# A change to a kernel

A Trainium2 kernel in raw Bass. Each change is traced through the code before it is run; then its result is given, and at the end why.

## The inputs

From the reference program:

~~~python
kernel_name = 'mk_seq_postln_d1_jaxref_r8_ce12b5'
_drawn_inputs = setup_inputs
def setup_inputs(seed: int=0):
    np.random.seed(seed)
    _w = jnp.asarray
    def _L0_attn_setup():
        import jax, jax.numpy as jnp
        import numpy as np
        LN_EPS = 1e-05
        DENOM_EPS = 1e-06
        NUM_HEADS = 16
        def _layer_norm(x, gamma, beta):
            mu = jnp.mean(x, axis=-1, keepdims=True)
            var = jnp.mean(jnp.square(x - mu), axis=-1, keepdims=True)
            return (x - mu) * jax.lax.rsqrt(var + LN_EPS) * gamma + beta
        key = jax.random.key(seed)
        k1, k2, k3 = jax.random.split(key, 3)
        B, L, D = (4, 512, 128)
        x = jax.random.normal(k1, (B, L, D), dtype=jnp.float32)
        gamma = jnp.ones((D,), dtype=jnp.float32)
        beta = jnp.zeros((D,), dtype=jnp.float32)
        Wqkv = jax.random.normal(k2, (D, 3 * D), dtype=jnp.float32) / np.sqrt(D)
        Wout = jax.random.normal(k3, (D, D), dtype=jnp.float32) / np.sqrt(D)
        return {'x': x, 'gamma': gamma, 'beta': beta, 'Wqkv': Wqkv, 'Wout': Wout}
    _L0_attn_in = _L0_attn_setup()
    def _L0_ffn_setup():
        import jax, jax.numpy as jnp
        import numpy as np
        B, S, D, E, F = (2, 256, 128, 14, 256)
        key = jax.random.key(seed)
        k = jax.random.split(key, 4)
        h = jax.random.normal(k[0], (B, S, D), dtype=jnp.float32)
        router_w = jax.random.normal(k[1], (D, E), dtype=jnp.float32) * 0.02
        w1 = jax.random.uniform(k[2], (E, D, F), dtype=jnp.float32, minval=-1.0, maxval=1.0) * float(np.sqrt(6.0 / D))
        w2 = jax.random.uniform(k[3], (E, F, D), dtype=jnp.float32, minval=-1.0, maxval=1.0) * float(np.sqrt(6.0 / F))
        b1 = jnp.zeros((E, F), dtype=jnp.float32)
        b2 = jnp.zeros((E, D), dtype=jnp.float32)
        return {'h': h, 'router_w': router_w, 'w1': w1, 'b1': b1, 'w2': w2, 'b2': b2}
    _L0_ffn_in = _L0_ffn_setup()
    _d = {'L0_attn_x': _L0_attn_in['x'], 'L0_attn_gamma': _L0_attn_in['gamma'], 'L0_attn_beta': _L0_attn_in['beta'], 'L0_attn_Wqkv': _L0_attn_in['Wqkv'], 'L0_attn_Wout': _L0_attn_in['Wout'], 'L0_ffn_router_w': _L0_ffn_in['router_w'], 'L0_ffn_w1': _L0_ffn_in['w1'], 'L0_ffn_b1': _L0_ffn_in['b1'], 'L0_ffn_w2': _L0_ffn_in['w2'], 'L0_ffn_b2': _L0_ffn_in['b2']}
    _x0 = _d['L0_attn_x']
    _d['L0_attn_x'] = jax.random.normal(jax.random.fold_in(jax.random.key(seed), 1), (2, 1024, 128), dtype=_x0.dtype)
    del _x0
    return _d
def setup_inputs(seed=0):
    import zlib
    import numpy as np
    out = dict(_drawn_inputs(seed))
    spreads = {'L0_attn_gamma': (1.0, 0.6),
     'L0_attn_beta': (0.0, 0.1),
     'L0_ffn_b1': (0.0, 0.784),
     'L0_ffn_b2': (0.0, 0.769)}
    factors = {}
    for name, (base, spread) in spreads.items():
        noise = np.random.default_rng([zlib.crc32(name.encode()), seed]).standard_normal(out[name].shape)
        drawn = base * np.exp(spread * noise) if base else spread * noise
        out[name] = jnp.asarray(drawn.astype(out[name].dtype))
    for name, factor in factors.items():
        out[name] = (out[name] * factor).astype(out[name].dtype)
    return out
~~~

## The kernel

This version passes the check below.

~~~python
from contextlib import ExitStack
import concourse.bass as bass
from concourse import mybir
F32 = mybir.dt.float32
BF16 = mybir.dt.bfloat16
F16 = mybir.dt.float16
I32 = mybir.dt.int32
ALU = mybir.AluOpType
ACT = mybir.ActivationFunctionType
AX = mybir.AxisListType.X
P = 128
D = 128
H, HD = 16, 8
E, F = 14, 256
B, S = 2, 1024
NT = B * S // P
C = 4
NC = NT // C
CB = NC // B
JB = S // P
FC = F // P
ROW = D + 1
WB = F + FC
LN_EPS = 1e-5
DENOM_EPS = 1e-6
U = 4
NP = NT + E - 1
TE = NT + 1
GROUPS = [(0, 4), (4, 8), (8, 12), (12, 14), (14, 15), (15, 16)]
KNOWN = "count() gives the number of experts that begin at or before a step, at most E - 1"
def done_after(j):
    return j - (E - 1) if 0 <= j - (E - 1) < NT else None
def group_of(t):
    return [start <= t < end for start, end in GROUPS].index(True)
def applied_at(j):
    first = [end - 1 + (E - 1) + 1 for start, end in GROUPS]
    return [t for t in range(NT) if first[group_of(t)] + (t - GROUPS[group_of(t)][0]) // 2 == j]
def build(nc, x, gamma, beta, wqkv, wout, router_w, w1, b1, w2, b2, out):
    with ExitStack() as ctx:
        def sb(name, shape, dt=F32):
            return ctx.enter_context(nc.sbuf_tensor(name, shape, dt))
        def ps(name, shape):
            return ctx.enter_context(nc.psum_tensor(name, shape, F32))
        def sem(name):
            return ctx.enter_context(nc.semaphore(name))
        x1_rows = nc.dram_tensor("x1_rows", [B * S, ROW], F32, kind="Internal").ap()
        out_rows = out.rearrange("b s d -> (b s) d")
        ident = sb("ident", [P, P])
        before = sb("before", [P, P], BF16)
        ones = sb("ones", [P, P], BF16)
        head_mask = sb("head_mask", [P, H])
        prio_i = sb("prio_i", [P, E], I32)
        prio = sb("prio", [P, E])
        step_i = sb("step_i", [P, E], I32)
        step_e = sb("step_e", [P, E])
        far = sb("far", [P, E])
        slot_i = sb("slot_i", [P, NT], I32)
        slot_no = sb("slot_no", [P, NT])
        col_i = sb("col_i", [P, P], I32)
        col_no = sb("col_no", [P, P], BF16)
        token_i = sb("token_i", [P, NT], I32)
        token_no = sb("token_no", [P, NT])
        wqkv_sb = sb("wqkv_sb", [P, 3 * D])
        wout_sb = sb("wout_sb", [P, D])
        rw_sb = sb("rw_sb", [P, E])
        vec_rows = sb("vec_rows", [E * FC + 2, P])
        vec_cols = sb("vec_cols", [P, E * FC + 2])
        w1_sb = sb("w1_sb", [P, E, WB])
        w2_sb = sb("w2_sb", [P, E, FC, D])
        b2_rows = sb("b2_rows", [E, D])
        b2_rest = sb("b2_rest", [E, 2, D])
        b2_part = sb("b2_part", [E, 3, D], BF16)
        b2_k = sb("b2_k", [P, E * D], BF16)
        x_sb = sb("x_sb", [P, NT, D])
        stats = sb("stats", [P, NT, 6])
        mv = sb("mv", [P, NT, 2])
        stats2 = sb("stats2", [P, NT, 6])
        mv2 = sb("mv2", [P, NT, 2])
        ve = sb("ve", [P, NT])
        ve2 = sb("ve2", [P, NT])
        rstd = sb("rstd", [P, NT])
        shift = sb("shift", [P, NT])
        rstd2 = sb("rstd2", [P, NT])
        exponent = sb("exponent", [P, C])
        xn = sb("xn", [P, NT, D])
        xn_t = sb("xn_t", [P, NT, P])
        q_exp = sb("q_exp", [P, NT * P])
        q_pos = sb("q_pos", [P, NT * P])
        q_t = sb("q_t", [P, NT, P])
        k_parts = sb("k_parts", [P, 2 * NT, D])
        k_exp, k_pos = k_parts[:, 0:NT, :], k_parts[:, NT:2 * NT, :]
        k_sb = sb("k_sb", [P, NT, D])
        v_sb = sb("v_sb", [P, NT, D + 1])
        kv_h = sb("kv_h", [P, B, D + H])
        den = sb("den", [P, C, H])
        rden = sb("rden", [P, C, H])
        att = sb("att", [P, NT, D])
        att_t = sb("att_t", [P, NT, P])
        pre = sb("pre", [P, NT, D])
        rows = sb("rows", [P, NT, ROW])
        x1_t = sb("x1_t", [P, NT, P])
        top = sb("top", [P, NT])
        is_top = sb("is_top", [P, C, E])
        ranked = sb("ranked", [P, C, E])
        first = sb("first", [P, NT])
        chosen = sb("chosen", [P, NT, E], BF16)
        lower = sb("lower", [P, NT, E], BF16)
        below = sb("below", [P, NT, E])
        e_exp = sb("e_exp", [P, NT, E])
        e_sum = sb("e_sum", [P, NT])
        place_m = sb("place_m", [P, NT, E])
        place_i = sb("place_i", [P, NT], I32)
        tile_i = sb("tile_i", [P, NT], I32)
        spot = sb("spot", [P, NT])
        in_tile = sb("in_tile", [P, NT, NT])
        ids = sb("ids", [P, NT, NT], F16)
        at_spot = sb("at_spot", [P, NT, P], BF16)
        source = sb("source", [P, NT], I32)
        begin_i = sb("begin_i", [P, E], I32)
        btile_i = sb("btile_i", [P, E], I32)
        begun = sb("begun", [P, E])
        count = sb("count", [P, 1])
        step_row = sb("step_row", [1, 32], I32)
        after_b = sb("after_b", [P, NT, E + 1])
        owner = sb("owner", [P, NT, E])
        share = sb("share", [P, NT, E])
        acc = sb("acc", [P, NT, ROW])
        xs_t = sb("xs_t", [P, NT, P])
        w1_cur = sb("w1_cur", [P, U, WB])
        hid = sb("hid", [P, U, FC, P])
        res = k_parts[:, 0:NT, :]
        st3 = sb("st3", [P, NT, 6])
        mv3 = sb("mv3", [P, NT, 2])
        ve3 = sb("ve3", [P, NT])
        rstd3 = sb("rstd3", [P, NT])
        ps_t = ps("ps_t", [P, C, P])
        ps_q = ps("ps_q", [P, C * P])
        ps_kv = ps("ps_kv", [P, C, 2 * D])
        ps_acc = ps("ps_acc", [P, 512])
        ps_num = ps("ps_num", [P, 2, 512])
        ps_o = ps("ps_o", [P, C, P])
        ps_kvh = ps_acc[:, 0:D + 1]
        ps_vec = ps_acc[:, 0:E * FC + 2]
        num_v = ps_num[:, :, 0:2 * (D + H)].rearrange("p b (i n) -> p b i n", i=2)
        def ps_lg(c):
            bank = ps_kv[:, 0, :] if c % 2 else ps_q
            return bank[:, 0:C * E].rearrange("p (i e) -> p i e", e=E)
        ps_rank = ps_acc[:, 0:TE * E].rearrange("p (t e) -> p t e", e=E)
        ps_src = ps_o[:, 0, 0:NT]
        ps_row = ps_t[0:1, 1, 0:32]
        ps_xt = [ps_t[:, 0, :], ps_q[:, 0:P]]
        ps_h = [ps_kv[:, 0, :].rearrange("p (c n) -> p c n", c=FC), ps_kv[:, 2, :].rearrange("p (c n) -> p c n", c=FC)]
        ps_y = [ps_num[:, 0, 0:D], ps_num[:, 1, 0:D]]
        x_in = [sem(f"x_in{c}") for c in range(NC)]
        vec_in, wqkv_in, wout_in, rw_in = sem("vec_in"), sem("wqkv_in"), sem("wout_in"), sem("rw_in")
        w1_in, w2_in, b2_in, b2k_in = sem("w1_in"), sem("w2_in"), sem("b2_in"), sem("b2k_in")
        pool_c = sem("pool_c")
        v_ones = sem("v_ones")
        vec_ps, vec_ok, b1_ok = sem("vec_ps"), sem("vec_ok"), sem("b1_ok")
        consts_ok = sem("consts_ok")
        b2_split, b2k_zero = sem("b2_split"), sem("b2k_zero")
        dve_s = sem("dve_s")
        ve_ok, rstd_ok = sem("ve_ok"), sem("rstd_ok")
        ve2_ok, rstd2_ok = sem("ve2_ok"), sem("rstd2_ok")
        ve3_ok, rstd3_ok = sem("ve3_ok"), sem("rstd3_ok")
        shift_ok = sem("shift_ok")
        xn_ok = sem("xn_ok")
        xt_ps, xt_ok = sem("xt_ps"), sem("xt_ok")
        q_ps, kv_ps = sem("q_ps"), sem("kv_ps")
        q_act, k_act, v_ok = sem("q_act"), sem("k_act"), sem("v_ok")
        q_ok, k_ok = sem("q_ok"), sem("k_ok")
        kvh_ps, kvh_ok = sem("kvh_ps"), sem("kvh_ok")
        num_ps, att_ok = sem("num_ps"), sem("att_ok")
        at_ps, at_ok = sem("at_ps"), sem("at_ok")
        wo_ps, pre_ok = sem("wo_ps"), sem("pre_ok")
        x1_ok, x1t_ps, x1t_ok = sem("x1_ok"), sem("x1t_ps"), sem("x1t_ok")
        lg_ps, chosen_ok, lower_ok = sem("lg_ps"), sem("chosen_ok"), sem("lower_ok")
        below_ok, eexp_ok = sem("below_ok"), sem("eexp_ok")
        weight_ok = sem("weight_ok")
        rk_ps, ids_ok, spot_ok = sem("rk_ps"), sem("ids_ok"), sem("spot_ok")
        src_ps, source_ok = sem("src_ps"), sem("source_ok")
        count_ok, row_ps, steps_ok = sem("count_ok"), sem("row_ps"), sem("steps_ok")
        x1_out = sem("x1_out")
        acc_in = [sem(f"acc_in{t}") for t in range(NT)]
        share_ok = sem("share_ok")
        px_ps, px_ok = sem("px_ps"), sem("px_ok")
        h_ps, hid_ok, y_ps, y_free = sem("h_ps"), sem("hid_ok"), sem("y_ps"), sem("y_free")
        y_ok, st3_ok, mv3_ok = sem("y_ok"), sem("st3_ok"), sem("mv3_ok")
        w1_cur_in = [sem(f"w1_cur_in{k}") for k in range(U)]
        out_in = sem("out_in")
        block = ctx.enter_context(nc.Block())
        N_CONSTS = 7
        (P_IDENT0, P_IDENT, P_BEF0, P_BEFORE, P_ONES, P_HM0, P_HM1, P_HEAD, P_PRIO, P_STEP, P_SLOT, P_COL,
         P_TOKENS, P_EXPONENT) = range(1, 15)
        def experts(engine):
            return nc.values_load_multi_w_load_instructions(step_row[0:1, 0:NP], engines=[engine.engine],
                                                            min_val=0, max_val=E - 1,
                                                            skip_runtime_bounds_check_because=KNOWN)[1]
        def tile_of(j, e):
            return nc.s_assert_within(j - e[j], max(0, j - (E - 1)), min(j, NT - 1),
                                      skip_runtime_bounds_check_because=KNOWN)
        @block.sync
        def _(sp):
            def load_x(c):
                b, h = c // CB, c % CB
                src = x[b].rearrange("(p j) d -> p j d", j=JB)[:, C * h:C * h + C, :]
                sp.dma_start(x_sb[:, C * c:C * c + C, :], src).then_inc(x_in[c], 16)
            load_x(0)
            load_x(1)
            load_x(2)
            load_x(3)
            sp.dma_start(wout_sb[:], wout).then_inc(wout_in, 16)
            sp.dma_start(rw_sb[:], router_w).then_inc(rw_in, 16)
            sp.dma_start(w1_sb[:, :, 0:F], w1.rearrange("e d f -> d e f")).then_inc(w1_in, 16)
            sp.dma_start(w2_sb[:], w2.rearrange("e (c f) d -> f e c d", f=P)).then_inc(w2_in, 16)
            sp.wait_ge(b2_split, 1)
            sp.wait_ge(b2k_zero, 1)
            for i in range(3):
                sp.dma_start(b2_k[i:i + 1, :], b2_part[:, i, :]).then_inc(b2k_in, 16)
            def store_x1(c):
                b, h = c // CB, c % CB
                sp.wait_ge(x1_ok, c + 1)
                sp.wait_ge(weight_ok, c + 1)
                dst = x1_rows.rearrange("(b p j) d -> b p j d", b=B, j=JB)[b][:, C * h:C * h + C, :]
                sp.dma_start(dst, rows[:, C * c:C * c + C, :]).then_inc(x1_out, 16)
            def load_w1(j):
                if j >= U:
                    sp.wait_ge(hid_ok, 2 * (j - U) + 2)
                sp.dma_start(w1_cur[:, j % U, :],
                             w1_sb[:, bass.ds(e[j], 1), :].rearrange("p a n -> p (a n)")).then_inc(w1_cur_in[j % U], 16)
            for c in range(NC):
                store_x1(c)
            sp.wait_ge(w1_in, 16)
            sp.wait_ge(b1_ok, 1)
            sp.wait_ge(steps_ok, 1)
            e = experts(sp)
            for j in range(NP):
                load_w1(j)
            sp.wait_ge(out_in, 16 * NT)
        @block.gpsimd
        def _(pool):
            pool.memset(ident[:], 0.0).then_inc(pool_c, 1)
            pool.wait_ge(pool_c, P_IDENT0)
            pool.affine_select(out=ident[:], in_=ident[:], compare_op=ALU.not_equal, fill=1.0, base=0,
                               pattern=[[-1, P]], channel_multiplier=1).then_inc(pool_c, 1)
            pool.memset(before[:], 1.0).then_inc(pool_c, 1)
            pool.wait_ge(pool_c, P_BEF0)
            pool.affine_select(out=before[:], in_=before[:], compare_op=ALU.is_gt, fill=0.0, base=0,
                               pattern=[[1, P]], channel_multiplier=-1).then_inc(pool_c, 1)
            pool.memset(ones[:], 1.0).then_inc(pool_c, 1)
            pool.memset(head_mask[:], 1.0).then_inc(pool_c, 1)
            pool.wait_ge(pool_c, P_HM0)
            pool.affine_select(out=head_mask[:], in_=head_mask[:], compare_op=ALU.is_ge, fill=0.0, base=0,
                               pattern=[[-HD, H]], channel_multiplier=1).then_inc(pool_c, 1)
            pool.wait_ge(pool_c, P_HM1)
            pool.affine_select(out=head_mask[:], in_=head_mask[:], compare_op=ALU.is_ge, fill=0.0, base=HD - 1,
                               pattern=[[HD, H]], channel_multiplier=-1).then_inc(pool_c, 1)
            pool.iota(prio_i[:], pattern=[[-1, E]], base=E, channel_multiplier=0).then_inc(pool_c, 1)
            pool.iota(step_i[:], pattern=[[-1, E]], base=0, channel_multiplier=1).then_inc(pool_c, 1)
            pool.iota(slot_i[:], pattern=[[P, NT]], base=0, channel_multiplier=1).then_inc(pool_c, 1)
            pool.iota(col_i[:], pattern=[[1, P]], base=0, channel_multiplier=0).then_inc(pool_c, 1)
            for b in range(B):
                t = pool.iota(token_i[:, b * JB:(b + 1) * JB], pattern=[[1, JB]], base=b * S, channel_multiplier=JB)
            t.then_inc(pool_c, 1)
            pool.memset(v_sb[:, :, D:D + 1], 1.0).then_inc(v_ones, 1)
            pool.memset(exponent[:], -0.5).then_inc(pool_c, 1)
            def power(out_, in_, done):
                pool.tensor_tensor(out_, in_, exponent[:, 0:in_.shape[1]], ALU.pow).then_inc(done, 1)
            def rstd_1(c):
                pool.wait_ge(ve_ok, c + 1)
                power(rstd[:, C * c:C * c + C], ve[:, C * c:C * c + C], rstd_ok)
            def rstd_2(c):
                pool.wait_ge(ve2_ok, c + 1)
                power(rstd2[:, C * c:C * c + C], ve2[:, C * c:C * c + C], rstd2_ok)
            def norm1(c):
                pool.wait_ge(x_in[c], 16)
                pool.wait_ge(shift_ok, c)
                for t in range(C * c, C * c + C):
                    pool.tensor_scalar(xn[:, t, :], x_sb[:, t, :], rstd[:, t:t + 1], shift[:, t:t + 1],
                                       ALU.mult, ALU.add).then_inc(xn_ok, 1)
            pool.wait_ge(pool_c, P_EXPONENT)
            rstd_1(0)
            rstd_1(1)
            norm1(1)
            rstd_1(2)
            norm1(2)
            rstd_1(3)
            norm1(3)
            rstd_2(0)
            rstd_2(1)
            rstd_2(2)
            rstd_2(3)
            last_token = pool.to_reg(B * S - 1)
            pool.wait_ge(x1_out, 16 * NC)
            pool.wait_ge(source_ok, 1)
            for t in range(NT):
                pool.indirect_dma_start(acc[:, t, :], None, x1_rows,
                                        bass.IndirectOffsetOnAxis(ap=source[:, t:t + 1], axis=0),
                                        bounds_check=last_token, oob_is_err=False).then_inc(acc_in[t], 16)
            stored = 0
            for j in range(NP + 3):
                for g, (start, end) in enumerate(GROUPS):
                    if done_after(j) == end - 1:
                        pool.wait_ge(ve3_ok, g + 1)
                        power(rstd3[:, start:end], ve3[:, start:end], rstd3_ok)
                for t in applied_at(j):
                    stored += 1
                    pool.wait_ge(y_ok, stored)
                    pool.indirect_dma_start(out_rows, bass.IndirectOffsetOnAxis(ap=source[:, t:t + 1], axis=0),
                                            res[:, t, :], None, bounds_check=last_token,
                                            oob_is_err=False).then_inc(out_in, 16)
        @block.scalar
        def _(act):
            act.dma_start(vec_rows[0:E * FC, :], b1.rearrange("e (c f) -> (e c) f", c=FC)).then_inc(vec_in, 16)
            act.dma_start(vec_rows[E * FC:E * FC + 1, :], gamma.rearrange("(a d) -> a d", a=1)).then_inc(vec_in, 16)
            act.dma_start(vec_rows[E * FC + 1:E * FC + 2, :], beta.rearrange("(a d) -> a d", a=1)).then_inc(vec_in, 16)
            act.dma_start(wqkv_sb[:], wqkv).then_inc(wqkv_in, 16)
            act.dma_start(b2_rows[:], b2).then_inc(b2_in, 16)
            def xt(c):
                act.wait_ge(xt_ps, c + 1)
                act.activation(xn_t[:, C * c:C * c + C, :], ps_t[:], ACT.Identity, bias=vec_cols[:, E * FC + 1:E * FC + 2],
                               scale=vec_cols[:, E * FC:E * FC + 1]).then_inc(xt_ok, 1)
            def q(c):
                act.wait_ge(q_ps, c + 1)
                act.activation(q_exp[:, c * C * P:(c + 1) * C * P], ps_q[:], ACT.Exp).then_inc(q_act, 1)
                act.activation(q_pos[:, c * C * P:(c + 1) * C * P], ps_q[:], ACT.Relu).then_inc(q_act, 1)
            def kv(c):
                act.wait_ge(kv_ps, c + 1)
                act.activation(k_exp[:, C * c:C * c + C, :], ps_kv[:, :, 0:D], ACT.Exp).then_inc(k_act, 1)
                act.activation(k_pos[:, C * c:C * c + C, :], ps_kv[:, :, 0:D], ACT.Relu).then_inc(k_act, 1)
                act.copy(v_sb[:, C * c:C * c + C, 0:D], ps_kv[:, :, D:2 * D]).then_inc(v_ok, 1)
            def at(c):
                act.wait_ge(at_ps, c + 1)
                act.copy(att_t[:, C * c:C * c + C, :], ps_o[:]).then_inc(at_ok, 1)
            def x1t(c):
                act.wait_ge(x1t_ps, c + 1)
                act.copy(x1_t[:, C * c:C * c + C, :], ps_t[:]).then_inc(x1t_ok, 1)
            def eexp(c):
                act.wait_ge(below_ok, c + 1)
                act.activation(e_exp[:, C * c:C * c + C, :], below[:, C * c:C * c + C, :], ACT.Exp).then_inc(eexp_ok, 1)
            act.preload_act_table(ACT.Exp)
            act.wait_ge(vec_ok, 1)
            xt(0)
            xt(1)
            q(0)
            kv(0)
            xt(2)
            q(1)
            kv(1)
            xt(3)
            q(2)
            at(0)
            kv(2)
            at(1)
            q(3)
            kv(3)
            x1t(0)
            x1t(1)
            eexp(0)
            at(2)
            eexp(1)
            at(3)
            x1t(2)
            x1t(3)
            eexp(2)
            eexp(3)
            def tile_t(t):
                act.wait_ge(px_ps, t + 1)
                act.copy(xs_t[:, t, :], ps_xt[t % 2]).then_inc(px_ok, 1)
            def gelu(j, k):
                act.wait_ge(h_ps, j + 1)
                for c in range(FC):
                    act.activation(hid[:, k, c, :], ps_h[j % 2][:, c, :], ACT.Gelu,
                                   bias=w1_cur[:, k, F + c:F + c + 1]).then_inc(hid_ok, 1)
            act.preload_act_table(ACT.Gelu)
            tile_t(0)
            tile_t(1)
            gelu(0, 0)
            for j in range(NP - 1):
                if j + 2 < NT:
                    tile_t(j + 2)
                gelu(j + 1, (j + 1) % U)
        @block.vector
        def _(dve):
            links = [0]
            def link(ins):
                links[0] += 1
                ins.then_inc(dve_s, 1)
                dve.wait_ge(dve_s, links[0])
            def step(ins):
                links[0] += 1
                ins.then_inc(dve_s, 1)
                return links[0]
            def after(n):
                dve.wait_ge(dve_s, n)
            dve.wait_ge(pool_c, P_TOKENS)
            dve.tensor_copy(prio[:], prio_i[:]).then_inc(consts_ok, 1)
            dve.tensor_copy(slot_no[:], slot_i[:]).then_inc(consts_ok, 1)
            dve.tensor_copy(col_no[:], col_i[:]).then_inc(consts_ok, 1)
            dve.tensor_copy(token_no[:], token_i[:]).then_inc(consts_ok, 1)
            dve.tensor_scalar(far[:], step_i[:], float(NT - 1), float(4 * NT), ALU.is_ge,
                              ALU.mult).then_inc(consts_ok, 1)
            dve.memset(after_b[:, :, E:E + 1], 0.0).then_inc(consts_ok, 1)
            dve.wait_ge(consts_ok, N_CONSTS - 1)
            dve.tensor_tensor(step_e[:], far[:], step_i[:], ALU.add).then_inc(consts_ok, 1)
            def stats1(c):
                dve.wait_ge(x_in[c], 16)
                ts = range(C * c, C * c + C)
                for t in ts:
                    last = dve.bn_stats(stats[:, t, :], x_sb[:, t, :])
                link(last)
                for t in ts:
                    last = dve.bn_aggr(mv[:, t, :], stats[:, t, :])
                link(last)
                dve.tensor_scalar(ve[:, C * c:C * c + C], mv[:, C * c:C * c + C, 1], LN_EPS, None,
                                  ALU.add).then_inc(ve_ok, 1)
            def shift1(c):
                o = slice(C * c, C * c + C)
                dve.wait_ge(rstd_ok, c + 1)
                dve.scalar_tensor_tensor(out=shift[:, o], in0=mv[:, o, 0], scalar=-1.0, in1=rstd[:, o],
                                         op0=ALU.mult, op1=ALU.mult).then_inc(shift_ok, 1)
            stats1(0)
            stats1(1)
            dve.wait_ge(rstd_ok, 1)
            for t in range(C):
                dve.tensor_scalar(xn[:, t, :], x_sb[:, t, :], mv[:, t, 0:1], rstd[:, t:t + 1],
                                  ALU.subtract, ALU.mult).then_inc(xn_ok, 1)
            shift1(1)
            dve.wait_ge(vec_ps, 1)
            dve.tensor_copy(vec_cols[:], ps_vec).then_inc(vec_ok, 1)
            stats1(2)
            dve.wait_ge(b2_in, 16)
            link(dve.tensor_copy(b2_part[:, 0, :], b2_rows[:]))
            link(dve.tensor_tensor(b2_rest[:, 0, :], b2_rows[:], b2_part[:, 0, :], ALU.subtract))
            link(dve.tensor_copy(b2_part[:, 1, :], b2_rest[:, 0, :]))
            link(dve.tensor_tensor(b2_rest[:, 1, :], b2_rest[:, 0, :], b2_part[:, 1, :], ALU.subtract))
            dve.tensor_copy(b2_part[:, 2, :], b2_rest[:, 1, :]).then_inc(b2_split, 1)
            dve.memset(b2_k[:].bitcast(I32), 0).then_inc(b2k_zero, 1)
            def elu_q(c):
                o = slice(c * C * P, (c + 1) * C * P)
                dve.wait_ge(q_act, 2 * c + 2)
                dve.scalar_tensor_tensor(out=q_t[:, C * c:C * c + C, :].rearrange("p i n -> p (i n)"), in0=q_exp[:, o],
                                         scalar=1.0, in1=q_pos[:, o], op0=ALU.min, op1=ALU.add).then_inc(q_ok, 1)
            def elu_k(c):
                o = slice(C * c, C * c + C)
                dve.wait_ge(k_act, 2 * c + 2)
                dve.scalar_tensor_tensor(out=k_sb[:, o, :], in0=k_exp[:, o, :], scalar=1.0, in1=k_pos[:, o, :],
                                         op0=ALU.min, op1=ALU.add).then_inc(k_ok, 1)
            def heads(b):
                dve.wait_ge(kvh_ps, b + 1)
                dve.wait_ge(pool_c, P_HEAD)
                dve.tensor_tensor(kv_h[:, b, 0:D].rearrange("p (h e) -> p h e", e=HD),
                                  ps_kvh[:, 0:D].rearrange("p (h e) -> p h e", e=HD),
                                  head_mask[:].unsqueeze(2).to_broadcast([P, H, HD]), ALU.mult).then_inc(kvh_ok, 1)
                dve.tensor_scalar(kv_h[:, b, D:D + H], head_mask[:], ps_kvh[:, D:D + 1], None,
                                  ALU.mult).then_inc(kvh_ok, 1)
            def divide(c):
                dve.wait_ge(num_ps, c + 1)
                link(dve.tensor_scalar(den[:].rearrange("p (b i) h -> p b i h", b=2), num_v[:, :, :, D:D + H],
                                       DENOM_EPS, None, ALU.add))
                link(dve.reciprocal(rden[:], den[:]))
                for b in range(2):
                    t = C * c + 2 * b
                    dve.tensor_tensor(att[:, t:t + 2, :].rearrange("p i (h e) -> p i h e", e=HD),
                                      num_v[:, b, :, 0:D].rearrange("p i (h e) -> p i h e", e=HD),
                                      rden[:, 2 * b:2 * b + 2, :].unsqueeze(3).to_broadcast([P, 2, H, HD]),
                                      ALU.mult).then_inc(att_ok, 1)
            def stats2_(c):
                ts = range(C * c, C * c + C)
                dve.wait_ge(wo_ps, c + 1)
                dve.scalar_tensor_tensor(out=pre[:, C * c:C * c + C, :], in0=x_sb[:, C * c:C * c + C, :], scalar=2.0,
                                         in1=ps_o[:], op0=ALU.mult, op1=ALU.add).then_inc(pre_ok, 1)
                dve.wait_ge(pre_ok, c + 1)
                for t in ts:
                    last = dve.bn_stats(stats2[:, t, :], pre[:, t, :])
                link(last)
                for t in ts:
                    last = dve.bn_aggr(mv2[:, t, :], stats2[:, t, :])
                link(last)
                dve.tensor_scalar(ve2[:, C * c:C * c + C], mv2[:, C * c:C * c + C, 1], LN_EPS, None,
                                  ALU.add).then_inc(ve2_ok, 1)
            def x1(c):
                dve.wait_ge(rstd2_ok, c + 1)
                for t in range(C * c, C * c + C):
                    last = dve.tensor_scalar(rows[:, t, 0:D], pre[:, t, :], mv2[:, t, 0:1], rstd2[:, t:t + 1],
                                             ALU.subtract, ALU.mult)
                last.then_inc(x1_ok, 1)
            def route(c):
                o = slice(C * c, C * c + C)
                lg = ps_lg(c)
                prio_b = prio[:].unsqueeze(1).to_broadcast([P, C, E])
                top_b = top[:, o].unsqueeze(2).to_broadcast([P, C, E])
                dve.wait_ge(lg_ps, c + 1)
                link(dve.tensor_reduce(top[:, o], lg, AX, ALU.max))
                link(dve.tensor_tensor(is_top[:], lg, top_b, ALU.is_equal))
                link(dve.tensor_tensor(ranked[:], is_top[:], prio_b, ALU.mult))
                link(dve.tensor_reduce(first[:, o], ranked[:], AX, ALU.max))
                first_b = first[:, o].unsqueeze(2).to_broadcast([P, C, E])
                dve.tensor_tensor(lower[:, o, :], first_b, prio_b, ALU.is_gt).then_inc(lower_ok, 1)
                dve.tensor_tensor(chosen[:, o, :], prio_b, first_b, ALU.is_equal).then_inc(chosen_ok, 1)
                dve.tensor_tensor(below[:, o, :], lg, top_b, ALU.subtract).then_inc(below_ok, 1)
            def weigh(c):
                o = slice(C * c, C * c + C)
                dve.wait_ge(eexp_ok, c + 1)
                link(dve.tensor_reduce(e_sum[:, o], e_exp[:, o, :], AX, ALU.add))
                dve.reciprocal(rows[:, o, D], e_sum[:, o]).then_inc(weight_ok, 1)
            def place():
                dve.wait_ge(rk_ps, NC)
                link(dve.tensor_tensor(place_m[:], ps_rank[:, 0:NT, :], chosen[:], ALU.mult))
                with nc.allow_low_precision(reason="places are whole numbers below 2**24"):
                    link(dve.tensor_reduce(place_i[:], place_m[:], AX, ALU.add))
                link(dve.tensor_scalar(tile_i[:], place_i[:], 7, None, ALU.logical_shift_right))
                dve.scalar_tensor_tensor(out=spot[:], in0=tile_i[:], scalar=float(-P), in1=place_i[:],
                                         op0=ALU.mult, op1=ALU.add)
                link(dve.tensor_tensor(in_tile[:], col_i[:, 0:NT].unsqueeze(1).to_broadcast([P, NT, NT]),
                                       tile_i[:].unsqueeze(2).to_broadcast([P, NT, NT]), ALU.is_equal))
                dve.tensor_tensor(ids[:], in_tile[:], token_no[:].unsqueeze(2).to_broadcast([P, NT, NT]),
                                  ALU.mult).then_inc(ids_ok, 1)
                for t in range(NT):
                    dve.tensor_scalar(at_spot[:, t, :], col_no[:], spot[:, t:t + 1], None,
                                      ALU.is_equal).then_inc(spot_ok, 1)
            def steps():
                link(dve.tensor_copy(begin_i[:], ps_rank[:, NT, :]))
                link(dve.tensor_scalar(btile_i[:], begin_i[:], 7, None, ALU.logical_shift_right))
                link(dve.tensor_tensor(begun[:, 1:E], btile_i[:, 1:E], step_e[:, 1:E], ALU.is_le))
                dve.tensor_reduce(count[:], begun[:, 1:E], AX, ALU.add).then_inc(count_ok, 1)
            def sources():
                dve.wait_ge(src_ps, 1)
                dve.tensor_copy(source[:], ps_src).then_inc(source_ok, 1)
            def owned():
                link(dve.tensor_tensor(after_b[:, :, 0:E], begin_i[:].unsqueeze(1).to_broadcast([P, NT, E]),
                                       slot_no[:].unsqueeze(2).to_broadcast([P, NT, E]), ALU.is_le))
                link(dve.tensor_tensor(owner[:], after_b[:, :, 0:E], after_b[:, :, 1:E + 1], ALU.subtract))
            shift1(2)
            stats1(3)
            elu_q(0)
            shift1(3)
            elu_k(0)
            elu_q(1)
            elu_k(1)
            dve.wait_ge(consts_ok, N_CONSTS)
            heads(0)
            divide(0)
            elu_q(2)
            divide(1)
            stats2_(0)
            elu_k(2)
            elu_q(3)
            x1(0)
            stats2_(1)
            elu_k(3)
            x1(1)
            route(0)
            heads(1)
            weigh(0)
            divide(2)
            route(1)
            divide(3)
            stats2_(2)
            weigh(1)
            stats2_(3)
            x1(2)
            dve.wait_ge(w1_in, 16)
            dve.tensor_copy(w1_sb[:, :, F:WB],
                            vec_cols[:, 0:E * FC].rearrange("p (e c) -> p e c", c=FC)).then_inc(b1_ok, 1)
            x1(3)
            route(2)
            weigh(2)
            route(3)
            weigh(3)
            place()
            steps()
            sources()
            dve.wait_ge(row_ps, 1)
            dve.tensor_copy(step_row[:], ps_row).then_inc(steps_ok, 1)
            owned()
            dve.wait_ge(steps_ok, 1)
            e = experts(dve)
            def weighted(t):
                dve.wait_ge(acc_in[t], 16)
                dve.tensor_scalar(share[:, t, :], owner[:, t, :], acc[:, t, D:D + 1], None,
                                  ALU.mult).then_inc(share_ok, 1)
            def add(j):
                tile = acc[:, bass.ds(tile_of(j, e), 1), 0:D].rearrange("p a d -> p (a d)")
                dve.wait_ge(share_ok, min(j, NT - 1) + 1)
                dve.wait_ge(y_ps, j + 1)
                if j:
                    dve.wait_ge(y_free, j)
                dve.scalar_tensor_tensor(out=tile, in0=ps_y[j % 2],
                                         scalar=share[:].rearrange("p t e -> p (t e)")[:, bass.ds(tile_of(j, e) * E + e[j], 1)],
                                         in1=tile, op0=ALU.mult, op1=ALU.add).then_inc(y_free, 1)
            def apply(t):
                dve.wait_ge(rstd3_ok, group_of(t) + 1)
                dve.tensor_scalar(res[:, t, :], acc[:, t, 0:D], mv3[:, t, 0:1], rstd3[:, t:t + 1],
                                  ALU.subtract, ALU.mult).then_inc(y_ok, 1)
            for j in range(NP + 3):
                if j < NT:
                    weighted(j)
                if j < NP:
                    add(j)
                t = done_after(j)
                if t is not None:
                    dve.wait_ge(y_free, j + 1)
                    dve.bn_stats(st3[:, t, :], acc[:, t, 0:D]).then_inc(st3_ok, 1)
                for a in applied_at(j):
                    apply(a)
                if t is not None:
                    dve.wait_ge(st3_ok, t + 1)
                    dve.bn_aggr(mv3[:, t, :], st3[:, t, :]).then_inc(mv3_ok, 1)
                for start, end in GROUPS:
                    if t == end - 1:
                        dve.wait_ge(mv3_ok, end)
                        dve.tensor_scalar(ve3[:, start:end], mv3[:, start:end, 1], LN_EPS, None,
                                          ALU.add).then_inc(ve3_ok, 1)
        @block.tensor
        def _(pe):
            def mm(o, l, r, start=True, stop=True):
                return pe.matmul(o, l, r, start=start, stop=stop)
            def tr_x(c):
                pe.wait_ge(xn_ok, C * c + C)
                if c:
                    pe.wait_ge(xt_ok, c)
                for i in range(C):
                    last = pe.transpose(ps_t[:, i, :], xn[:, C * c + i, :], ident[:])
                last.then_inc(xt_ps, 1)
            def proj_q(c):
                pe.wait_ge(xt_ok, c + 1)
                if c:
                    pe.wait_ge(q_act, 2 * c)
                mm(ps_q[:], wqkv_sb[:, 0:D], xn_t[:, C * c:C * c + C, :].rearrange("p i n -> p (i n)")).then_inc(q_ps, 1)
            def proj_kv(c):
                if c:
                    pe.wait_ge(v_ok, c)
                    pe.wait_ge(k_act, 2 * c)
                for i in range(C):
                    last = mm(ps_kv[:, i, :], xn_t[:, C * c + i, :], wqkv_sb[:, D:3 * D])
                last.then_inc(kv_ps, 1)
            def sum_kv(c):
                if c == CB:
                    pe.wait_ge(kvh_ok, 2)
                pe.wait_ge(k_ok, c + 1)
                pe.wait_ge(v_ok, c + 1)
                for t in range(C * c, C * c + C):
                    last = mm(ps_kvh, k_sb[:, t, :], v_sb[:, t, :], t % JB == 0, t % JB == JB - 1)
                if c % CB == CB - 1:
                    last.then_inc(kvh_ps, 1)
            def num(c):
                pe.wait_ge(kvh_ok, 2 * (c // CB) + 2)
                pe.wait_ge(q_ok, c + 1)
                if c:
                    pe.wait_ge(att_ok, 2 * c)
                for i in range(C):
                    last = mm(num_v[:, i // 2, i % 2, :], q_t[:, C * c + i, :], kv_h[:, c // CB, :])
                last.then_inc(num_ps, 1)
            def tr_att(c):
                pe.wait_ge(att_ok, 2 * c + 2)
                if c:
                    pe.wait_ge(pre_ok, c)
                for i in range(C):
                    last = pe.transpose(ps_o[:, i, :], att[:, C * c + i, :], ident[:])
                last.then_inc(at_ps, 1)
            def proj_out(c):
                pe.wait_ge(at_ok, c + 1)
                for i in range(C):
                    last = mm(ps_o[:, i, :], att_t[:, C * c + i, :], wout_sb[:])
                last.then_inc(wo_ps, 1)
            def tr_x1(c):
                pe.wait_ge(x1_ok, c + 1)
                pe.wait_ge(xt_ok, NC)
                if c:
                    pe.wait_ge(x1t_ok, c)
                for i in range(C):
                    last = pe.transpose(ps_t[:, i, :], rows[:, C * c + i, 0:D], ident[:])
                last.then_inc(x1t_ps, 1)
            def logits(c):
                pe.wait_ge(x1t_ok, c + 1)
                if c == 0:
                    pe.wait_ge(q_act, 2 * NC)
                elif c == 1:
                    pe.wait_ge(k_act, 2 * NC)
                    pe.wait_ge(v_ok, NC)
                else:
                    pe.wait_ge(below_ok, c - 1)
                for i in range(C):
                    last = mm(ps_lg(c)[:, i, :], x1_t[:, C * c + i, :], rw_sb[:])
                last.then_inc(lg_ps, 1)
            def ranks(c):
                pe.wait_ge(lower_ok, c + 1)
                pe.wait_ge(chosen_ok, c + 1)
                if c == 0:
                    pe.wait_ge(kvh_ok, 2 * B)
                for t in range(C * c, C * c + C):
                    mm(ps_rank, ones[:], lower[:, t:t + 1, :].to_broadcast([P, TE, E]), t == 0, False)
                    if t + 1 < NT:
                        mm(ps_rank[:, t + 1:NT, :], ones[:], chosen[:, t:t + 1, :].to_broadcast([P, NT - 1 - t, E]),
                           False, False)
                mm(ps_rank[:, C * c:C * c + C, :], before[:], chosen[:, C * c:C * c + C, :],
                   False, c == NC - 1).then_inc(rk_ps, 1)
            def invert():
                pe.wait_ge(ids_ok, 1)
                pe.wait_ge(pre_ok, NC)
                for t in range(NT):
                    pe.wait_ge(spot_ok, t + 1)
                    last = mm(ps_src, at_spot[:, t, :], ids[:, t, :], t == 0, t == NT - 1)
                last.then_inc(src_ps, 1)
            pe.wait_ge(pool_c, P_IDENT)
            pe.wait_ge(vec_in, 48)
            pe.transpose(ps_vec, vec_rows[:], ident[0:E * FC + 2, 0:E * FC + 2]).then_inc(vec_ps, 1)
            tr_x(0)
            tr_x(1)
            pe.wait_ge(wqkv_in, 16)
            proj_q(0)
            proj_kv(0)
            tr_x(2)
            proj_q(1)
            proj_kv(1)
            pe.wait_ge(v_ones, 1)
            pe.wait_ge(vec_ok, 1)
            sum_kv(0)
            tr_x(3)
            proj_q(2)
            sum_kv(1)
            num(0)
            proj_kv(2)
            tr_att(0)
            num(1)
            pe.wait_ge(wout_in, 16)
            proj_out(0)
            proj_q(3)
            tr_att(1)
            proj_kv(3)
            proj_out(1)
            sum_kv(2)
            tr_x1(0)
            pe.wait_ge(rw_in, 16)
            logits(0)
            tr_x1(1)
            sum_kv(3)
            num(2)
            pe.wait_ge(pool_c, P_ONES)
            pe.wait_ge(consts_ok, N_CONSTS)
            ranks(0)
            logits(1)
            tr_att(2)
            num(3)
            proj_out(2)
            ranks(1)
            tr_att(3)
            proj_out(3)
            tr_x1(2)
            logits(2)
            tr_x1(3)
            ranks(2)
            logits(3)
            ranks(3)
            invert()
            pe.wait_ge(count_ok, 1)
            pe.wait_ge(x1t_ok, NC)
            mm(ps_row, count[:], ident[:, 0:32]).then_inc(row_ps, 1)
            def turn(t):
                pe.wait_ge(acc_in[t], 16)
                if t >= 2:
                    pe.wait_ge(px_ok, t - 1)
                pe.transpose(ps_xt[t % 2], acc[:, t, 0:D], ident[:]).then_inc(px_ps, 1)
            def hidden(j):
                pe.wait_ge(px_ok, min(j, NT - 1) + 1)
                pe.wait_ge(w1_cur_in[j % U], 16 * (j // U) + 16)
                tile = xs_t[:, bass.ds(tile_of(j, e), 1), :].rearrange("p a n -> p (a n)")
                for c in range(FC):
                    last = mm(ps_h[j % 2][:, c, :], w1_cur[:, j % U, c * P:(c + 1) * P], tile)
                last.then_inc(h_ps, 1)
            def output(j):
                pe.wait_ge(hid_ok, 2 * j + 2)
                if j >= 2:
                    pe.wait_ge(y_free, j - 1)
                for c in range(FC):
                    mm(ps_y[j % 2], hid[:, j % U, c, :], w2_sb[:, bass.ds(e[j], 1), c, :].rearrange("p a n -> p (a n)"),
                       c == 0, False)
                mm(ps_y[j % 2], ones[:], b2_k[:, bass.ds(e[j] * D, D)], False, True).then_inc(y_ps, 1)
            pe.wait_ge(steps_ok, 1)
            e = experts(pe)
            pe.wait_ge(w2_in, 16)
            pe.wait_ge(b2k_in, 48)
            turn(0)
            turn(1)
            hidden(0)
            for j in range(NP):
                if j + 1 < NP:
                    hidden(j + 1)
                if j + 2 < NT:
                    turn(j + 2)
                output(j)
INPUTS = ["L0_attn_x", "L0_attn_gamma", "L0_attn_beta", "L0_attn_Wqkv", "L0_attn_Wout", "L0_ffn_router_w",
          "L0_ffn_w1", "L0_ffn_b1", "L0_ffn_w2", "L0_ffn_b2"]
def kernel(**inputs):
    import numpy as np
    import concourse.bacc as bacc
    from concourse.bass_utils import run_bass_kernel_spmd
    nc = bacc.Bacc("TRN2", target_bir_lowering=False, num_devices=1)
    arrays, args = {}, []
    for name in INPUTS:
        arrays[name] = np.ascontiguousarray(inputs[name])
        args.append(nc.dram_tensor(name, arrays[name].shape, F32, kind="ExternalInput").ap())
    out = nc.dram_tensor("out", arrays["L0_attn_x"].shape, F32, kind="ExternalOutput").ap()
    build(nc, *args, out)
    result = run_bass_kernel_spmd(nc, [arrays], core_ids=[0])
    return result.results[0]["out"]
~~~

## The check

Each version is built for the chip and then run in the instruction-level simulator with its race detector on. The run must end, and the outputs must be finite and agree with the reference within bounds. A version can fail by a data race, a semaphore race, a deadlock, NaN or inf, wrong values, a read of memory that it has not written, or a refusal by the build. The simulator fills memory that was never written with NaN and refuses most reads of bytes that still belong to an earlier tile.

## Change 1, to the kernel above

~~~diff
--- before.py
+++ after.py
@@ -145,6 +145,7 @@
         def ps_lg(c):
             bank = ps_kv[:, 0, :] if c % 2 else ps_q
             return bank[:, 0:C * E].rearrange("p (i e) -> p i e", e=E)
+        ps_idle = ps_num[:, 0, 0:224]
         ps_rank = ps_acc[:, 0:TE * E].rearrange("p (t e) -> p t e", e=E)
         ps_src = ps_o[:, 0, 0:NT]
         ps_row = ps_t[0:1, 1, 0:32]
@@ -616,6 +617,12 @@
         def _(pe):
             def mm(o, l, r, start=True, stop=True):
                 return pe.matmul(o, l, r, start=start, stop=stop)
+            def add_nothing(n):
+                for i in range(n):
+                    mm(ps_rank, ones[:], b2_k[:, 0:TE * E].rearrange("p (t e) -> p t e", e=E), False, False)
+            def keep_busy(n):
+                for i in range(n):
+                    mm(ps_idle, ones[:], b2_k[:, 0:224])
             def tr_x(c):
                 pe.wait_ge(xn_ok, C * c + C)
                 if c:
@@ -740,20 +747,30 @@
             pe.wait_ge(pool_c, P_ONES)
             pe.wait_ge(consts_ok, N_CONSTS)
             ranks(0)
+            pe.wait_ge(b2k_zero, 1)
             logits(1)
             tr_att(2)
             num(3)
             proj_out(2)
             ranks(1)
+            add_nothing(2)
             tr_att(3)
+            add_nothing(5)
             proj_out(3)
+            add_nothing(24)
             tr_x1(2)
+            add_nothing(5)
             logits(2)
             tr_x1(3)
+            add_nothing(4)
             ranks(2)
             logits(3)
+            add_nothing(10)
             ranks(3)
+            pe.wait_ge(att_ok, 2 * NC)
+            keep_busy(14)
             invert()
+            keep_busy(4)
             pe.wait_ge(count_ok, 1)
             pe.wait_ge(x1t_ok, NC)
             mm(ps_row, count[:], ident[:, 0:32]).then_inc(row_ps, 1)
@@ -781,7 +798,9 @@
             e = experts(pe)
             pe.wait_ge(w2_in, 16)
             pe.wait_ge(b2k_in, 48)
+            keep_busy(24)
             turn(0)
+            keep_busy(6)
             turn(1)
             hidden(0)
             for j in range(NP):
~~~

### Trace

1. The diff, hunk by hunk.
 - Hunk 1: adds the name `ps_idle = ps_num[:, 0, 0:224]`, a view of bank 0 of `ps_num`; no new allocation.
 - Hunk 2: adds `add_nothing(n)`, n matmuls of `ones[:]` and `b2_k[:, 0:238]` into `ps_rank` with start False; adds `keep_busy(n)`, n matmuls of `ones[:]` and `b2_k[:, 0:224]` into `ps_idle` with start True.
 - Hunk 3: after `ranks(0)` adds `pe.wait_ge(b2k_zero, 1)`; then `add_nothing` of 2, 5, 24, 5, 4 and 10 up to `ranks(3)`; then `pe.wait_ge(att_ok, 2 * NC)`, `keep_busy(14)`, `invert()`, `keep_busy(4)`.
 - Hunk 4: after `pe.wait_ge(b2k_in, 48)` adds `keep_busy(24)`, and `keep_busy(6)` between `turn(0)` and `turn(1)`.

2. Operand legality. `TE * E` = 17 * 14 = 238 columns; `b2_k` is `[P, E * D]` = [128, 1792] in BF16, so both slices lie inside it. `ones` is [128, 128] BF16, so both operands are BF16 with K = 128 and M = 128. 238 fp32 are 952 bytes and 224 are 896, each within one 2 KiB bank. TensorE reads SBUF and writes PSUM. The shapes close.

3. Does the new wait on `b2k_zero` hang or misread its semaphore? The only increment is `dve.memset(b2_k[:].bitcast(I32), 0).then_inc(b2k_zero, 1)`, in the vector block after the `b2_split` step. It depends on `b2_in` and earlier vector work, not on `ranks(0)` or anything later on PE. In fact `ranks(0)` waits `lower_ok` 1, incremented by `route(0)`, which vector issues well after the memset. The wait is met, and no other increment can meet it. No deadlock here. `ones` is covered by `pe.wait_ge(pool_c, P_ONES)`, which stands before `ranks(0)`.

4. The accumulation group in `ps_rank`. `ranks(0)` issues `mm(ps_rank, ones[:], lower..., t == 0, False)` at t = 0 with start True over all 238 columns; later ones have start False. The Trainium skill's PSUM page says a start matmul clears the written bits of the whole bank in the quadrants, and later ones add where the bit is set. The bank is `ps_acc`, shared with `ps_kvh` and `ps_vec`. `sum_kv(3)`, its last user there, is before `ranks(0)`, and `ranks(0)` waits `kvh_ok` 4. All six `add_nothing` calls fall between `ranks(0)` and the last matmul of `ranks(3)`, and no start matmul lands in that bank between them. The vector reads of `ps_rank` in `place()` and `steps()` follow `rk_ps` at 4, and no `add_nothing` follows `ranks(3)`. So the bank side holds: each such matmul adds the column sums of `b2_k[:, 0:238]` to every row of `ps_rank`.

5. Who writes the bytes of `b2_k` that these matmuls read? Two writers: the memset above, and on the sync engine:
 `sp.wait_ge(b2_split, 1)`, `sp.wait_ge(b2k_zero, 1)`, then for i = 0, 1, 2 `sp.dma_start(b2_k[i:i + 1, :], b2_part[:, i, :]).then_inc(b2k_in, 16)`.
 Those DMAs fill all 1792 columns of partitions 0, 1 and 2 with the three BF16 parts of `b2`. Columns 0 to 127 belong to expert 0, and columns 128 to 237 to expert 1.

6. Are the matmuls ordered against those DMAs? The PE wait is on `b2k_zero` at 1, the same value that releases the sync engine to issue the DMAs. So both sides start from the memset. The PE's wait on their completion, `pe.wait_ge(b2k_in, 48)`, comes only after `experts(pe)`, behind all of `add_nothing`, `keep_busy(14)` and `keep_busy(4)`. Could some other wait carry the order? No other engine waits on `b2k_in`. After the DMAs sync goes on to `store_x1(c)`, whose `x1_out` is waited on by gpsimd, and PE sees that first through `acc_in`, in `turn`. Even that would not order the reads of `add_nothing`, `keep_busy(14)` and `keep_busy(4)`, which all come before `turn`. Nor does sync wait on any PE increment that follows `add_nothing` before issuing the DMAs.

7. First trip: `add_nothing(2)` after `ranks(1)` reads partitions 0 to 127 of `b2_k`, columns 0 to 237. The DMA for i = 0 writes partition 0 of the same columns. `b2k_in` may stand anywhere from 0 to 48, and nothing on PE looks at it. The middle trip, `add_nothing(24)`, and the last, `add_nothing(10)`, are the same. A read and a write of the same SBUF bytes stand unordered.

8. Would the order matter in value? The sum over partitions is 0 if the DMAs land later. If they landed earlier, it is the sum of the three parts, that is `b2` itself, drawn by the setup with spread 0.769. Those DMAs were released early in the kernel, long before `ranks(1)`, so they have most likely landed. The 2 + 5 + 24 + 5 + 4 + 10 = 50 matmuls would then add about 50 times `b2` to the places in `ps_rank`, which ought to be whole numbers. Places, `tile_i`, `spot` and begins would all be wrong. That is a second fault, of values, behind the unordered access.

9. The idle bank. `ps_idle` is bank 0 of `ps_num`, and `ps_y[0]` is its first 128 columns. The vector reads by `divide(3)` end with `att_ok` 8; `pe.wait_ge(att_ok, 2 * NC)` covers them, including the earlier `den` read. `divide` issues no later PSUM read there. `keep_busy(24)` and `keep_busy(6)` precede `output(0)`, whose first matmul has start True, and `add(0)` reads only after `y_ps` 1. The bank closes: the values left in the first 128 columns are overwritten, and the rest is not read. The `b2_k` reads of `keep_busy(14)` and `keep_busy(4)` share the unordered access of step 6; the 24 and 6 come after `b2k_in` 48 and are ordered.

10. Forecast. PSUM groups, semaphores and shapes hold. The fault met first is the PE read of `b2_k` partitions 0 to 2 with no wait on `b2k_in`, unordered with the three sync-queue DMAs on every schedule, which the race detector is expected to report. The wrong places follow behind it if the run were to go on.

Verdict before the run: it fails with a data race (chance of passing: 3 in 100).

### Result

The version failed with a data race.

~~~text
RaceCondition: Single-core race (core 0)
READ(b2_k) without proper synchronization with prior op WRITE(b2_k) that updates b2k_in to 16, but this READ only waited on b2k_in >= 0. The prior op is SDMA packets on HWDGE queue of SP (qSPDynamicHW) engines 0,1,2,3,4,5,6,7,8,9,10,11,12,13 (#8 on engine 0).
Prior Instruction I-62 :  SP DMACopy wait:S[b2k_zero]>=1 out=[dt.bfloat16@b2_k_set:[[1792, 1], [128, 14], [1, 128]]] in=[dt.bfloat16@b2_part_set:[[384, 14], [1, 1], [1, 128]]] queue=qSPDynamicHW mode=Copy oob_is_err=True cce_op=AluOpType.bypass single_packet=False ant_dge_precooked=False  update:S[b2k_in]+=16
Current Instruction I-2013 :  PE Matmult out=[dt.float32@ps_acc_set:[[512, 128], [1, 238]]] in=[dt.bfloat16@b2_k_set:[[1792, 128], [1, 238]], dt.bfloat16@ones_set:[[128, 128], [1, 128]]] start_tensor_calc=False stop_tensor_calc=False tile_size=(128, 128) tile_position=(0, 0) 
~~~

## Trying a fix

Steps 6 and 7 found it: I-62 is a sync DMA into `b2_k`; I-2013, 238 columns wide into `ps_acc`, is an `add_nothing` matmul waiting on `b2k_in >= 0`. Step 8 rules out waiting longer: the operand must stay zero. A separate zero tile serves `keep_busy` too.

~~~diff
--- before.py
+++ after.py
@@ -72,4 +72,5 @@
         b2_part = sb("b2_part", [E, 3, D], BF16)
         b2_k = sb("b2_k", [P, E * D], BF16)
+        zeros = sb("zeros", [P, TE * E], BF16)
         x_sb = sb("x_sb", [P, NT, D])
         stats = sb("stats", [P, NT, 6])
@@ -161,4 +162,5 @@
         consts_ok = sem("consts_ok")
         b2_split, b2k_zero = sem("b2_split"), sem("b2k_zero")
+        zeros_ok = sem("zeros_ok")
         dve_s = sem("dve_s")
         ve_ok, rstd_ok = sem("ve_ok"), sem("rstd_ok")
@@ -438,4 +440,5 @@
             dve.tensor_copy(b2_part[:, 2, :], b2_rest[:, 1, :]).then_inc(b2_split, 1)
             dve.memset(b2_k[:].bitcast(I32), 0).then_inc(b2k_zero, 1)
+            dve.memset(zeros[:], 0.0).then_inc(zeros_ok, 1)
             def elu_q(c):
                 o = slice(c * C * P, (c + 1) * C * P)
@@ -620,8 +623,8 @@
             def add_nothing(n):
                 for i in range(n):
-                    mm(ps_rank, ones[:], b2_k[:, 0:TE * E].rearrange("p (t e) -> p t e", e=E), False, False)
+                    mm(ps_rank, ones[:], zeros[:].rearrange("p (t e) -> p t e", e=E), False, False)
             def keep_busy(n):
                 for i in range(n):
-                    mm(ps_idle, ones[:], b2_k[:, 0:224])
+                    mm(ps_idle, ones[:], zeros[:, 0:224])
             def tr_x(c):
                 pe.wait_ge(xn_ok, C * c + C)
@@ -748,5 +751,5 @@
             pe.wait_ge(consts_ok, N_CONSTS)
             ranks(0)
-            pe.wait_ge(b2k_zero, 1)
+            pe.wait_ge(zeros_ok, 1)
             logits(1)
             tr_att(2)
~~~

`zeros` has one writer, the vector memset, and PE waits for it before every new matmul, so no DMA can meet those reads and `ps_rank` receives exact zeros. The memset depends on nothing PE does after the wait, so no deadlock arises. The tile adds 476 bytes per partition to roughly 204,300, below the usable 208 KiB. One semaphore is added. A hidden objection to the idle bank or the open group remains possible but unlikely. Chance of passing: 93 in 100.

The patched version passed the check.

The run confirms that no race is left and that the values agree; the patched version was not run on a chip. The patch cures the fault: both helpers read a tile with a single writer, and all 50 `add_nothing` matmuls and every `keep_busy` call stay. It costs 476 bytes per partition, one vector memset and one semaphore. Moving `keep_busy` to `zeros` was not tested alone; the reported race is on an `add_nothing` matmul, and that `keep_busy(14)` and `keep_busy(4)` read `b2_k` equally unordered follows from the code, as step 9 says.

## Why change 1 failed

The deciding rule is from the Trainium skill's DMA page: a DMA's data counts as landed only at the full semaphore count, and `b2k_zero` counts a memset, not the DMAs that it releases.

In the passing kernel the PE read `b2_k` only in `output`, after `pe.wait_ge(b2k_in, 48)`.

A chip would be harmed: each of the 50 matmuls that read `b2_k` after the DMAs had landed would add `b2` to the places. The failing version was not run on a chip.

The trace in hindsight. The forecast was right. Step 6 decided it, with step 5 naming the second writer. The result settles that the checker sees the read as unordered; it does not settle step 8, the wrong places, since the check stopped at the race. The patched version lacks that second fault as well, since `zeros` stays zero after its memset; waiting for `b2k_in` at 48 with the old operand would have ordered the read and kept the wrong values.

To carry over. When added filler matmuls borrow a buffer because it was zeroed, look for every later write to the buffer, such as a DMA released by the semaphore that announces the zeros. Check that each such write is ordered against the reads: either the write waits until the reads are done, or the reads wait for the write, for a DMA at its full count. In the second case check also that the bytes read are still zero after the wait.
